# A change to a kernel

A Trainium2 kernel in raw Bass. Each change is traced through the code before it is run; then its result is given, and at the end why.

## The inputs

The reference program's inputs, by name, type and shape:

~~~text
L0_attn_hidden_states: float32 [4, 512, 512]
L0_attn_Wq: float32 [512, 2048]
L0_attn_Wk: float32 [512, 2048]
L0_attn_Wv: float32 [512, 2048]
L0_attn_Wo: float32 [2048, 512]
L0_attn_bo: float32 [512]
L0_ffn_gate_w: float32 [8, 512]
L0_ffn_gate_proj_w: float32 [8, 256, 512]
L0_ffn_up_proj_w: float32 [8, 256, 512]
L0_ffn_down_proj_w: float32 [8, 512, 256]
L0_c: float32 [4, 512]
L0_wmod: float32 [512, 3072]
L1_attn_W_in: float32 [1024, 512]
L1_attn_W_out: float32 [512, 1024]
L1_attn_A_theta: float32 [2, 512, 16]
L1_attn_B_real: float32 [2, 512, 16]
L1_attn_B_imag: float32 [2, 512, 16]
L1_attn_C_real: float32 [2, 512, 16]
L1_attn_C_imag: float32 [2, 512, 16]
L1_attn_norm_w: float32 [512]
L1_ffn_w_gate: float32 [512, 2048]
L1_ffn_w_up: float32 [512, 2048]
L1_ffn_w_down: float32 [2048, 512]
L1_c: float32 [4, 512]
L1_wmod: float32 [512, 3072]
~~~

## The kernel

This version passes the check below. Parts that the changes do not touch are left out, as marked.

~~~python
import math
from contextlib import ExitStack
import concourse.bass as bass
from concourse import mybir
F32 = mybir.dt.float32
F32R = mybir.dt.float32r
BF16 = mybir.dt.bfloat16
I32 = mybir.dt.int32
U32 = mybir.dt.uint32
ALU = mybir.AluOpType
ACT = mybir.ActivationFunctionType
AX_X = mybir.AxisListType.X
P = 128
NB = 4
S = 512
H = 512
NT = S // P
NC = H // P
# ... lines 19 to 32 left out
ROW_KIND = {(0, SB): R_SB0, (0, CB): R_CB0, (0, GAT): R_GA0, (0, GBT): R_GB0, (1, SA): R_Q1, (1, CA): R_P1, (1, GAT): R_R1, (1, GBT): R_GB1}
MOD_PARTS = [(0, GAT), (0, SB), (0, CB), (0, GBT), (1, GAT), (1, SA), (1, CA), (1, SB), (1, CB), (1, GBT)]
# ... lines 35 to 38 left out
X0_AT, X0_COUNT = (0, 1, 0, 0), (16, 16, 32, 48)
ROW_LOADS = {"A": -32 * (GA - 1), "D": 32}
CAP = NB * S
MT = P
# ... lines 43 to 51 stand in the diff
        return j
    return (g - 1) * (NSA + NSE) + (NSA + j if j < 3 else 2 * NSA - 1)
def split_e_at(g, j):
    return (g - 1) * (NSA + NSE) + (2 * NSA + j)
# ... lines 56 to 91 left out
def plan_ring():
    at, n = {("ln", 0, 0, 0): 0, ("ln", 0, 0, 1): 2}, 4
    size = {"tail": NT, "ln": NC // 2, "mod": 1, "rt": 1, "pf": 1}
    for stage, groups in (("A", GA), ("B", 0), ("C", 1), ("D", GD)):
        for part in FRONT + BACK if stage == "B" else []:
            at[part] = n
            n += size[part[0]]
        for g in range(groups):
            for b in range(NB):
# ... lines 101 to 110 left out
                for part in parts:
                    at[part] = n
                    n += size[part[0]]
    at[("tail", "D", GD - 1, 3)] = n
    return at
RING = plan_ring()
# ... lines 117 to 145 left out
    for b in range(NB):
        step_c(b)
    grouped(step_d, GD)
    epi()
# ... lines 150 to 156 stand in the diff
            return ctx.enter_context(nc.sbuf_tensor(name, shape, dt))
        def sem(name):
            return ctx.enter_context(nc.semaphore(name))
        x = sb("x", [P, NB * NT, H])
        stage = sb("stage", [P, 2, 1024])
        tmp = sb("tmp", [P, 2, S])
        row = sb("row", [P, 2, H])
        xnb = sb("xnb", [P, NT * HP])
        xn = xnb[:, 0:NT * H].rearrange("p (t n) -> p t n", t=NT)
        ident = sb("ident", [P, P])
        modc = sb("modc", [P, 4, 2, NC, NB])
        scT = sb("scT", [P, 2, NC, NB])
        cTs = sb("cTs", [P, 2, NC, NB])
        kcoef = sb("kcoef", [P, 8])
        st6 = sb("st6", [P, NT, 6])
        mv = sb("mv", [P, NT, 2])
        ve = sb("ve", [P, NT])
        tiny = sb("tiny", [P, 1])
        na = sb("na", [P, NT])
# ... lines 176 to 182 stand in the diff
        gwr = sb("gwr", [P, NC, 8])
        m4 = sb("m4", [P, 2, NT])
        mark = sb("mark", [1, len(MOD_PARTS)])
        def shared(makers):
            outs = []
            for maker in makers:
                with ExitStack() as part:
                    outs.append(maker(lambda name, shape, dt=F32: part.enter_context(
                        nc.sbuf_tensor(name, shape, dt))))
# ... lines 192 to 201 stand in the diff
            return a("W1a", [P, 4096], F32R), a("W2", [P, 4096], F32R), a("w2_pad", [P, 16]), a("W1b", [P, 4096], F32R)
        def over_w2(a):
            return a("before_xw", [P, 4096]), a("xw", [P, 2, NT, H])
        def over_mods(a):
            return a("before_mw", [P, 4096]), a("mw", [P, NC * H]), a("prow", [NB, 4, H])
        def over_x0(a):
            return a("before_x0", [P, 4096]), a("x0", [P, 2, NT, H])
        def over_h1(a):
            return a("before_h1", [P, 6144]), a("h1", [P, NT, HP])
        ((W1a, W2, _, W1b), WB, (_, xw), (_, mw, prow), (_, x0), (_, h1)) = shared(
            [weights, lambda a: a("WB", [P, 2, 2, 3072], F32R), over_w2, over_mods, over_x0, over_h1])
        hold2 = sb("hold2", [P, 12304])
        def over_pro(a):
            return a("before_wm", [P, 2064]), a("wm", [P, 2, NC * H])
        def over_a(a):
            return (a("kt", [P, 2, 2, 256], F32R), a("vt", [P, 2, 2, 2, VW], F32R), a("qt", [P, 2, 2, S], F32R),
                    a("ot", [P, 2, 2, S], F32R), a("kvb", [P, 2, 2, P], F32R), a("rr", [P, 2, S]),
                    a("bor", [P, H]), a("colrow", [NB, H]))
        def over_ot(a):
# ... lines 221 to 233 stand in the diff
        wo = W1b[:, 2048:4096].rearrange("p (s c n) -> p s c n", s=2, c=2)
        esp = W2[:, :].rearrange("p (x s n) -> p x s n", x=2, s=2)
        M = M_[:, :].rearrange("p (s c n) -> p s c n", s=2, c=NC)
        gud = [w[:, :].rearrange("p (r s u c n) -> p r s u c n", r=2, s=2, u=2, c=NC) for w in (W1a, W1b)]
        wdd = W2[:, :].rearrange("p (s r n) -> p s r n", s=2, r=4)
        yn = [ct[:, 0, :], ct[:, 1, :], cs[:, 0, :], cs[:, 1, :]]
        hb = [xnb[:, :].rearrange("p (t n) -> p t n", t=NT), h1[:, :, :], h2[:, 0, :, :], h2[:, 1, :, :]]
# ... lines 241 to 249 left out
        pmask, base, desc = scratch(0, NT + 1, 8), scratch(40, 8), scratch(48, 8)
# ... lines 251 to 253 left out
        th, si, alt = scratch(208, 16), scratch(224, TABW), scratch(264, 8)
        ev, sv, pv = scratch(272, TABW), scratch(312, TABW), scratch(352, TABW)
        tri = scratch(392, 8, 8)
        gate_, gp = scratch(456, TABW, 7), scratch(736, TABW, 7)
        cmp = scratch(736, 8, 16)
        lg, pe8, c8, sel = scratch(456, NT, 8), scratch(488, NT, 8), scratch(520, NT, 8), scratch(552, 2, NT, 8)
        def xn_of(k, b):
            if k == 1:
                return hb[b][:, :, 3:3 + H]
# ... lines 263 to 268 left out
        mod_row = [colrow[:, :] if r is None else prow[:, r, :] for r in ROW_OF]
# ... lines 270 to 272 left out
        bank = [ctx.enter_context(nc.psum_tensor(f"bank{i}", [P, 512], F32)) for i in range(8)]
        TAIL = bank[2:4]
# ... lines 275 to 345 left out
        at_hi = sem("b_act_hi")
        at_lo = sem("b_act_lo")
        dn_full = sem("b_down_full")
        y_evac = sem("b_slot_out_weighted")
# ... lines 350 to 357 stand in the diff
        m_full = sem("m_full")
        m_hi = sem("m_hi")
        m_lo = sem("m_lo")
        y_full = sem("c_y_full")
# ... lines 362 to 366 left out
        d_silu = sem("d_silu_done")
        d_h = sem("d_h_done")
        d_abs = sem("d_abs_done")
        d_sp = sem("d_sparsify_chain")
# ... lines 371 to 376 stand in the diff
        def _(sp):
            sp.dma_start(cTs[:, :, :, :], cT).then_inc(c_loaded, 16)
            def mod_load(i):
# ... lines 380 to 409 left out
            def zero_rows(g, b):
                sp.wait_ge(zero_ready, 1)
                dst = hs_d[bass.ds(((g - 1) * NB + b) * ZERO_ROWS, ZERO_ROWS), :]
                sp.dma_start(dst.rearrange("(p r) n -> p (r n)", p=P).rearrange("p (k m) -> p k m", k=8),
                             bor[:, 0:ZW].unsqueeze(1).to_broadcast([P, 8, ZW])).then_inc(zero_done, 16)
            def load_x_again(b):
# ... lines 416 to 418 left out
                else:
                    sp.wait_ge(ring_done, RING[("tail", "A", GA - 1, {2: 0, 3: 2}[b])] + NT)
                sp.dma_start(x0[:, X0_AT[b], :, :], x_in[b].rearrange("(t p) n -> p t n", p=P)) \
# ... lines 422 to 430 stand in the diff
                    sp.wait_ge(pj_full, 6 * NB * GA)
                    sp.wait_ge(ring_done, RING[("tail", *LAST_A)] + NT)
                elif e == 1:
# ... lines 434 to 436 left out
                else:
                    end = sp.value_load(tab[0:1, TAB_END, e - 2:e - 1], min_val=1, max_val=SLOTS)
# ... lines 439 to 441 left out
            def mrow_load(b):
# ... lines 443 to 448 left out
                for k, kind in enumerate((R_CB0, R_SB0)):
                    sp.dma_start(mrow[:, k, :], rows_d[kind, b, :].partition_broadcast(P)).then_inc(bmrow_full, 16)
# ... lines 451 to 453 left out
            def pro():
                for part in (SA, CA):
                    sp.dma_start(wm[:, part, :], wmod0[part]).then_inc(wm_loaded[part], 16)
# ... lines 457 to 461 left out
                sp.dma_start(bor[:, :], bo.partition_broadcast(P)).then_inc(bo_loaded, 16)
# ... lines 463 to 515 left out
            def slots():
                sp.wait_ge(tab_ready, 1)
                load_expert(2)
                for i in range(8):
                    sp.dma_start(mst[:, i, :], winout[i]).then_inc(m_loaded, 16)
                load_expert(3)
                wd_slice(0, 0)
                wd_slice(0, 1)
# ... lines 524 to 533 stand in the diff
                    wd_slice(0, 2)
                    wd_slice(0, 3)
            def step_d(g, b):
                if b == 0:
# ... lines 538 to 555 left out
        def _(pe):
# ... lines 557 to 560 left out
            def hcol(c, b, t):
                return lambda s: hT[:, s, c, b * S + t * P:b * S + (t + 1) * P]
            def hrow(c, b):
                return lambda s: hT[:, s, c, b * S:(b + 1) * S]
# ... lines 565 to 568 left out
            def par_of(stage, g, b, t):
                base = RING[("tail", stage, g if isinstance(g, int) else 1, b)]
                return (base + t) % 2
# ... lines 572 to 585 left out
            def router(b):
# ... lines 587 to 590 left out
                for t in range(NT):
                    for c in range(NC):
                        last = pe.matmul(o[:, t * 8:(t + 1) * 8],
                                         hF[:, c, b * S + t * P:b * S + (t + 1) * P], gwr[:, c, :],
                                         start=c == 0, stop=c == NC - 1)
                last.then_inc(ring_full, 1)
            def prefix(b):
# ... lines 598 to 602 left out
                for t in range(NT):
                    last = pe.matmul(o[:, (t + 1) * 8:(NT + 1) * 8], ones[:, :],
                                     pmask[:, t:t + 1, :].to_broadcast([P, NT - t, 8]), start=False, stop=t == NT - 1,
# ... lines 606 to 629 left out
            def pro():
# ... lines 631 to 633 left out
                for part in (SA, CA):
                    pe.wait_ge(wm_loaded[part], 16)
                    mod_product(bank[part], wm[:, part, :], 0).then_inc(mrow_full, 1)
                for part in (SA, CA):
                    pe.wait_ge(mrow_copied, part + 1)
                    mod_columns(bank[6 + part], prow[:, part, :]).then_inc(col_full, 1)
# ... lines 640 to 768 left out
            def down(i):
                pe.wait_ge(at_lo, i + 1)
                if i >= 2:
                    pe.wait_ge(y_evac, i - 1)
# ... lines 773 to 789 left out
            def back():
                pe.wait_ge(m_scaled, 8)
                for half, banks in ((0, (0, 1)), (1, (4, 5))):
                    if half == 0:
                        pe.wait_ge(s_p, SLOTS)
# ... lines 795 to 803 left out
            def step_c(b):
                need_h(2, b)
                if b == 0:
                    pe.wait_ge(m_lo, 4)
                    pe.wait_ge(y_evac, SLOTS)
# ... lines 809 to 856 left out
        def _(act):
            def load_row(stage_, g, b):
                kind = {"A": R_GA0, "D": R_GB1}[stage_]
                if b == 0 and isinstance(g, int) and g == (GA - 1 if stage_ == "A" else 0):
                    act.wait_ge(row_stored[kind], 16)
# ... lines 862 to 944 left out
            def out_hi(s, pair):
                act.wait_ge(o_num, s * 2 + (pair - 1))
                act.activation(ot[:, HI, pair, :], num[:, pair, :], ACT.Copy).then_inc(o_hi, 1)
            def num_out(s, pair):
# ... lines 949 to 953 left out
                act.activation(num[HD:P, pair, :], low[HD:P, :], ACT.Copy).then_inc(n_out, 1)
            def step_a(g, b):
# ... lines 956 to 992 left out
                for pair in range(2):
# ... lines 994 to 996 left out
                    act.activation(qt[:, HI, pair, :], bank[pair][:, :], ACT.Relu).then_inc(pj_hi, 1)
# ... lines 998 to 1004 left out
                kv = bank[4][:, 0:2 * VW].rearrange("p (a n) -> p a n", a=2)
                for lo in (0, HD):
                    q, other = slice(lo, lo + HD), slice(HD - lo, P - lo)
                    act.activation(kvb[q, HI, :, q], kv[q, :, q], ACT.Copy)
                    ins = act.activation(kvb[q, HI, :, other], kv[q, :, P:P + 1].to_broadcast([HD, 2, HD]), ACT.Copy)
# ... lines 1010 to 1029 left out
            def slots():
                def rows_hi(i):
# ... lines 1032 to 1034 left out
                    act.activation(hts[:, i % 2, HI, :, :], bank[4][:, :].rearrange("p (c n) -> p c n", c=NC), ACT.Copy) \
                        .then_inc(th_hi, 1)
                def silu(i):
# ... lines 1038 to 1040 left out
                    act.activation(sgs[:, i % 2, :].rearrange("p (k n) -> p k n", k=2),
                                   bank[i % 2][:, :].rearrange("p (k u n) -> p k u n", k=2, u=2)[:, :, 0, :], ACT.Silu) \
                        .then_inc(s_silu, 1)
                def act_hi(i):
# ... lines 1045 to 1047 left out
                    act.activation(at[:, i % 2, HI, :, :], bank[5][:, 0:2 * MT].rearrange("p (k n) -> p k n", k=2), ACT.Copy) \
                        .then_inc(at_hi, 1)
                def rows_load(i):
                    if i >= 3:
                        act.wait_ge(th_full, i - 2)
                        act.wait_ge(sm_done, i - 2)
                    at_ = act.value_load(tab[0:1, TAB_ROW, i:i + 1], min_val=0, max_val=HS_ROWS - MT)
                    act.dma_start(hg[:, i % 3, :], hs_d[bass.ds(at_, MT), :]).then_inc(hg_full[i % 3], 16)
# ... lines 1056 to 1062 left out
                for i in range(SLOTS):
                    if i >= 1:
                        act_hi(i - 1)
                    if i + 1 < SLOTS:
                        rows_hi(i + 1)
                    silu(i)
                    if i + 4 < SLOTS:
                        rows_load(i + 4)
                    if 16 <= i < 24:
                        if i == 16:
                            act.wait_ge(m_loaded, 16 * 8)
                        act.activation(mst[:, i - 16, 512:1024], mst[:, i - 16, 512:1024], ACT.Copy,
                                       scale=kcoef[:, i - 16:i - 15]).then_inc(m_scaled, 1)
                act_hi(SLOTS - 1)
            def back():
                crows(0, 0)
                crows(1, 0)
                for half, banks in ((0, (0, 1)), (1, (4, 5))):
                    act.wait_ge(m_full, half + 1)
                    for j in range(2):
                        act.activation(M[:, HI, 2 * half + j, :], bank[banks[j]][:, :], ACT.Copy).then_inc(m_hi, 1)
                ln_out((2, 0), 0)
# ... lines 1085 to 1089 left out
            def step_c(b):
# ... lines 1091 to 1094 left out
                for t in range(NT):
# ... lines 1096 to 1101 left out
                    act.activation(sqj[:, :], bank[YB[n % 6]][:, :], ACT.Square,
# ... lines 1103 to 1108 left out
            def step_d(g, b):
# ... lines 1110 to 1113 left out
                def absolute(r):
# ... lines 1115 to 1120 left out
                    act.activation(ab4[:, r, :], hh[:, r, :], ACT.Abs).then_inc(d_abs, 1)
                for r in range(4):
# ... lines 1123 to 1127 left out
                    act.activation(hh[:, r, :], bank[r % 2][:, :], ACT.Silu).then_inc(d_silu, 1)
# ... lines 1129 to 1144 left out
                for r in range(4):
                    act.wait_ge(d_sp, s * NSP + (NSP - 3 + r))
                    act.activation(ad[:, r, HI, :], hh[:, r, :], ACT.Copy).then_inc(d_hi, 1)
# ... lines 1148 to 1154 left out
        def _(dve):
# ... lines 1156 to 1159 left out
            def seq(ins, which):
                chain[which] += 1
                link(ins, {"ln": ln_chain, "p": pchain, "rt": rt_chain}[which], chain[which])
# ... lines 1163 to 1212 left out
            def apply_rows(b):
# ... lines 1214 to 1219 left out
                if b == 0:
                    dve.wait_ge(id_ready, 4)
# ... lines 1222 to 1231 left out
            def gated(b):
# ... lines 1233 to 1236 left out
                for t in range(NT):
                    dve.tensor_tensor(xg[:, t, :], xg[:, t, :], crow[:, 0, :], ALU.mult).then_inc(pq_mul, 1)
                for t in range(NT):
                    dve.wait_ge(pq_mul, NT * b + t + 1)
                    dve.tensor_tensor(xg[:, t, :], xg[:, t, :], crow[:, 1, :], ALU.add).then_inc(pq_sum, 1)
            def routing_constants():
                dve.wait_ge(split_done, BASE_D)
                seq(dve.memset(pmask[:, NT, :], 0.0), "rt")
                seq(dve.tensor_scalar(base, iota8[:, :], float(CAP), None, ALU.mult), "rt")
                seq(dve.tensor_scalar(desc, iota8[:, :], -1.0, 8.0, ALU.mult, ALU.add), "rt")
                seq(dve.memset(si[0:1, 0:1], 0.0), "rt")
                size = 1
                while size < TABW:
                    more = min(size, TABW - size)
                    seq(dve.tensor_scalar(si[0:1, size:size + more], si[0:1, 0:more], float(size), None, ALU.add), "rt")
                    size += more
                seq(dve.tensor_scalar(th[0:1, :], si[0:1, 0:16], float(MT), None, ALU.mult), "rt")
# ... lines 1254 to 1258 left out
            def logits(b):
# ... lines 1260 to 1265 left out
                seq(dve.tensor_reduce(m4[:, 0, :], lg[:, :, :], AX_X, ALU.max), "rt")
                dve.tensor_tensor(lg[:, :, :], lg[:, :, :], m4[:, 0, :].unsqueeze(2).to_broadcast([P, NT, 8]),
                                  ALU.subtract).then_inc(rt_sub, 1)
            def choice(b):
                def wide(v):
                    return v.unsqueeze(2).to_broadcast([P, NT, 8])
                tt = dve.tensor_tensor
                low = desc.unsqueeze(1).to_broadcast([P, NT, 8])
                dve.wait_ge(rt_exp, b + 1)
                seq(dve.tensor_reduce(m4[:, 0, :], pe8[:, :, :], AX_X, ALU.add), "rt")
                seq(dve.reciprocal(m4[:, 1, :], m4[:, 0, :]), "rt")
                seq(tt(pe8[:, :, :], pe8[:, :, :], wide(m4[:, 1, :]), ALU.mult), "rt")
                for k in range(2):
                    seq(dve.tensor_reduce(vv[:, k, :], pe8[:, :, :], AX_X, ALU.max), "rt")
                    seq(tt(c8[:, :, :], pe8[:, :, :], wide(vv[:, k, :]), ALU.is_ge), "rt")
                    seq(tt(c8[:, :, :], c8[:, :, :], low, ALU.mult), "rt")
                    seq(dve.tensor_reduce(mm, c8[:, :, :], AX_X, ALU.max), "rt")
                    seq(tt(sel[:, k, :, :], low, wide(mm), ALU.is_equal), "rt")
# ... lines 1284 to 1289 left out
                seq(tt(hb[b][:, :, 0:HP:HP - 1].rearrange("p t k -> p k t"), vv, rden.unsqueeze(1).to_broadcast([P, 2, NT]), ALU.mult), "rt")
            def positions(b):
# ... lines 1292 to 1294 left out
                seq(dve.tensor_tensor(rk, TAIL[n % 2][:, 0:NT * 8].rearrange("p (t e) -> p t e", t=NT),
                                      base.unsqueeze(1).to_broadcast([P, NT, 8]), ALU.add), "rt")
                dve.tensor_tensor(base, base, TAIL[n % 2][:, NT * 8:(NT + 1) * 8], ALU.add).then_inc(ring_read, 1)
                for k in range(2):
                    seq(dve.tensor_tensor(prod[:, k, :, :], sel[:, k, :, :], rk, ALU.mult), "rt")
                seq(dve.tensor_reduce(posf, prod, AX_X, ALU.add), "rt")
# ... lines 1301 to 1303 left out
            def slot_table():
                def one(v):
                    return v[0:1]
                tt = dve.tensor_tensor
                dve.wait_ge(ring_read, RING[("pf", NB - 1)] + 1)
                seq(dve.scalar_tensor_tensor(out=one(cnt), in0=iota8[0:1, :], scalar=-float(CAP), in1=one(base),
                                             op0=ALU.mult, op1=ALU.add), "rt")
                seq(tt(one(cmp), one(cnt).unsqueeze(2).to_broadcast([1, GE, 16]),
                       one(th).unsqueeze(1).to_broadcast([1, GE, 16]), ALU.is_gt), "rt")
                seq(dve.tensor_reduce(one(tl), one(cmp), AX_X, ALU.add), "rt")
                seq(tt(one(tri), one(tri), one(tl).unsqueeze(1).to_broadcast([1, GE, GE]), ALU.mult), "rt")
                seq(dve.tensor_reduce(one(endv), one(tri), AX_X, ALU.add), "rt")
                wide = [1, TABW, GE - 1]
                seq(tt(one(gate_), one(si).unsqueeze(2).to_broadcast(wide),
                       endv[0:1, 0:GE - 1].unsqueeze(1).to_broadcast(wide), ALU.is_ge), "rt")
                seq(dve.tensor_reduce(one(ev), one(gate_), AX_X, ALU.add), "rt")
                for weight, total in ((tl, sv), (alt, pv)):
# ... lines 1321 to 1326 stand in the diff
                seq(dve.tensor_scalar(tab[:, TAB_ROW, :], one(sv), float(MT), None, ALU.mult), "rt")
                seq(dve.tensor_copy(tab[:, TAB_W, :], one(ev)), "rt")
                seq(dve.tensor_copy(tab[:, TAB_BUF, :], one(pv)), "rt")
                dve.tensor_copy(tab[:, TAB_END, 0:GE], one(endv)).then_inc(tab_ready, 1)
            def pro():
# ... lines 1332 to 1334 left out
                dve.memset(vt[:, :, HI, :, P:VW].bitcast(F32), 1.0)
                dve.memset(vt[:, :, LO, :, P:VW].bitcast(F32), 0.0).then_inc(aconst, 1)
# ... lines 1337 to 1339 left out
                for part in (SA, CA):
                    dve.wait_ge(mrow_full, part + 1)
                    dve.tensor_copy(prow[:, part, :], bank[part][0:NB, :]).then_inc(mrow_copied, 1)
                for part in (SA, CA):
                    dve.wait_ge(col_full, part + 1)
                    dve.tensor_scalar(modc[:, 0, part, :, :],
                                      bank[6 + part][:, 0:16].rearrange("p (c b) -> p c b", c=NC),
# ... lines 1347 to 1349 left out
                for c in range(NC):
                    dve.wait_ge(h_hi, c + 1)
                    dve.tensor_tensor(hT[:, LO, c, 0:S], tmp[:, c % 2, :], hT[:, HI, c, 0:S].bitcast(F32),
# ... lines 1353 to 1386 left out
            def tail_evac(stage_, g, b, t):
# ... lines 1388 to 1396 left out
                if ts == "A" and not (isinstance(tg, int) and tg == GA - 1):
# ... lines 1398 to 1400 left out
                    if isinstance(tg, int) and tg == 0 and tb < NB - 1:
                        if t == 0 and tb == 0:
                            dve.wait_ge(bo_loaded, 16)
                        dve.tensor_tensor(xt, TAIL[par][:, :], bor[:, :], ALU.add).then_inc(ring_read, 1)
# ... lines 1405 to 1419 left out
            def invert(s, pair, halves=(0, 1)):
                dve.wait_ge(n_out, s * 2 + (pair - 1))
                for half in halves:
                    h = slice(half * 256, (half + 1) * 256)
                    dve.reciprocal(rr[:, pair, h], rr[:, pair, h]).then_inc(r_rec, 1)
# ... lines 1425 to 1432 left out
            def step_a(g, b):
# ... lines 1434 to 1437 left out
                for t in range(NT):
# ... lines 1439 to 1441 left out
                    dve.tensor_tensor(vt[:, t % 2, LO, :, 0:P],
                                      bank[t % 2][:, 256:512].rearrange("p (a n) -> p a n", a=2),
                                      vt[:, t % 2, HI, :, 0:P].bitcast(F32), ALU.subtract).then_inc(pj_lo, 1)
# ... lines 1445 to 1471 left out
                for pair in range(2):
                    dve.wait_ge(pj_hi, s * 6 + (5 + pair))
                    dve.scalar_tensor_tensor(out=qt[:, LO, pair, :], in0=bank[pair][:, :], scalar=0.0,
                                             in1=qt[:, HI, pair, :].bitcast(F32), op0=ALU.max,
# ... lines 1476 to 1481 left out
                kv = bank[4][:, 0:2 * VW].rearrange("p (a n) -> p a n", a=2)
                for lo in (0, HD):
                    q, other = slice(lo, lo + HD), slice(HD - lo, P - lo)
                    dve.tensor_tensor(kvb[q, LO, :, q], kv[q, :, q], kvb[q, HI, :, q].bitcast(F32), ALU.subtract)
                    last = dve.tensor_tensor(kvb[q, LO, :, other], kv[q, :, P:P + 1].to_broadcast([HD, 2, HD]),
                                             kvb[q, HI, :, other].bitcast(F32), ALU.subtract)
# ... lines 1488 to 1491 left out
                if first and b == 3:
                    tuple_coefficients()
                    dve.wait_ge(acc_begun, 1)
                    dve.memset(bor[:, :], 0.0).then_inc(zero_ready, 1)
# ... lines 1496 to 1519 left out
            def slots():
                def rows_lo(i):
                    dve.wait_ge(th_hi, i + 1)
                    dve.tensor_tensor(hts[:, i % 2, LO, :, :], bank[4][:, :].rearrange("p (c n) -> p c n", c=NC),
                                      hts[:, i % 2, HI, :, :].bitcast(F32), ALU.subtract).then_inc(th_lo, 1)
                def product(i):
# ... lines 1526 to 1528 left out
                    dve.tensor_tensor(pps[:, i % 2, :].rearrange("p (k n) -> p k n", k=2),
                                      sgs[:, i % 2, :].rearrange("p (k n) -> p k n", k=2),
                                      bank[i % 2][:, :].rearrange("p (k u n) -> p k u n", k=2, u=2)[:, :, 1, :],
                                      ALU.mult).then_inc(s_p, 1)
                def act_lo(i):
                    dve.wait_ge(at_hi, i + 1)
                    dve.tensor_tensor(at[:, i % 2, LO, :, :], bank[5][:, 0:2 * MT].rearrange("p (k n) -> p k n", k=2),
                                      at[:, i % 2, HI, :, :].bitcast(F32), ALU.subtract).then_inc(at_lo, 1)
# ... lines 1537 to 1553 stand in the diff
                    if i >= 1:
                        act_lo(i - 1)
                    if i + 1 < SLOTS:
                        rows_lo(i + 1)
# ... lines 1558 to 1561 left out
                act_lo(SLOTS - 1)
                weighted(SLOTS - 1)
            def back():
                stats((2, 0), range(NT))
                ln_apply(2, 0)
                for half, banks in ((0, (0, 1)), (1, (4, 5))):
                    for j in range(2):
                        m = 2 * half + j
                        dve.wait_ge(m_hi, m + 1)
                        dve.tensor_tensor(M[:, LO, m, :], bank[banks[j]][:, :], M[:, HI, m, :].bitcast(F32),
# ... lines 1572 to 1576 left out
            def step_c(b):
# ... lines 1578 to 1581 left out
                seq(dve.tensor_scalar(ve[:, :], ssum[:, :], 1.0 / H, EPS_RMS, ALU.mult, ALU.add), "ln")
                inv_sqrt()
                dve.wait_ge(crow_full[2], 16 * (b + 1))
                for t in range(NT):
# ... lines 1586 to 1588 left out
                    dve.scalar_tensor_tensor(out=yn[n % 4], in0=bank[YB[n % 6]][:, :],
                                             scalar=rstd[:, t:t + 1], in1=crow[:, 2, :], op0=ALU.mult,
# ... lines 1591 to 1593 left out
            def step_d(g, b):
# ... lines 1595 to 1599 left out
                for r in range(4):
                    dve.wait_ge(du_full, s * 4 + (r + 1))
                    dve.wait_ge(d_silu, s * 4 + (r + 1))
                    dve.tensor_tensor(hh[:, r, :], hh[:, r, :], bank[4 + r % 2][:, :], ALU.mult).then_inc(d_h, 1)
# ... lines 1604 to 1613 left out
                c01, c23, fa, fb, fs, ft = (fl[:, i, :] for i in range(6))
# ... lines 1615 to 1618 left out
                op(tt(mx[:, :], a[0], a[1], ALU.max))
# ... lines 1620 to 1656 left out
        def _(pool):
# ... lines 1658 to 1664 left out
            def split_a(g, j):
                w, at = ((W1a, 0), (W1a, 1024), (W1b, 0), (W1b, 2048))[j]
                off = (2048, 2048, 1024, 1024)[j]
                wsplit(split_a_at(g, j), j, w[:, at + off:at + off + 1024], w[:, at:at + 1024])
            def split_e(g, j):
                wsplit(split_e_at(g, j), j, esp[:, j % 2, LO, :], esp[:, j % 2, HI, :])
            def split_d(g, j):
                n = split_d_at(g, j)
                if j < 4:
                    w, at = (W1a, W1a, W1b, W1b)[j], (j % 2) * 2048
                    wsplit(n, j, w[:, at + 1024:at + 2048], w[:, at:at + 1024])
                else:
                    at = (j - 4) * 1024
                    wsplit(n, j, W2[:, 2048 + at:2048 + at + 1024], W2[:, at:at + 1024])
            def passed(n):
                pool.wait_ge(ring_done, n)
                pool.wait_ge(ring_read, n + 1)
                pool.memset(mark[:, 0:1], 0.0).then_inc(ring_done, 1)
            def ln_out(ln, half):
# ... lines 1684 to 1686 left out
                for i in range(2):
# ... lines 1688 to 1692 left out
                    hs = slice(b * S, (b + 1) * S)
                    lo_part(hT[:, LO, c, hs], tmp[:, n % 2, :], hT[:, HI, c, hs]).then_inc(ring_done, 1)
# ... lines 1695 to 1702 left out
            def add_tail(tail, n0):
                ts, tg, tb = tail
                key = RING[("tail", ts, tg if isinstance(tg, int) else 1, tb)]
                for t in range(NT):
                    if ts == "A" and not (isinstance(tg, int) and tg == GA - 1):
                        pool.wait_ge(ring_done, n0 + t)
                        pool.wait_ge(ring_read, n0 + (t + 1))
                        pool.tensor_tensor(mark[:, 2:3], mark[:, 0:1], mark[:, 1:2], ALU.add).then_inc(ring_done, 1)
# ... lines 1711 to 1723 left out
            def pro():
                pool.memset(ident[:, :], 0.0).then_inc(zeroed, 1)
                pool.wait_ge(zeroed, 1)
                pool.affine_select(out=ident[:, :], in_=ident[:, :], compare_op=ALU.not_equal, fill=1.0, base=0,
# ... lines 1728 to 1738 stand in the diff
                chained(pool.memset(ones[:, :], 1.0))
                pool.wait_ge(gw_loaded, 16)
                pool.affine_select(out=upper[:, :], in_=ones[:, :], compare_op=ALU.is_gt, fill=0.0, base=0,
                                   pattern=[[1, P]], channel_multiplier=-1).then_inc(routing_consts, 1)
# ... lines 1743 to 1754 left out
            def mod_out(g, b, place):
                for i, use in mod_uses(g, b, place):
# ... lines 1757 to 1764 left out
                    else:
                        pool.memset(mark[:, i:i + 1], 0.0).then_inc(ring_done, 1)
            def mod_rows(g, b):
                for i in MOD_FINISH[b]:
                    kind, v = ROW_KIND[MOD_PARTS[i]], mod_row[i]
                    pool.wait_ge(ring_done, RING[("mod", i, "col" if MOD_PARTS[i] in COL_KIND else "row")] + 1)
                    if kind == R_GB1:
                        pool.wait_ge(row_stored[R_R1], 16)
                    if kind in (R_GA0, R_GB0, R_R1, R_GB1):
                        gate(v)
                    elif kind == R_Q1:
                        chained(pool.tensor_tensor(v, v, prow[:, GATE1, :], ALU.mult))
                    elif kind == R_CB0:
                        chained(pool.tensor_scalar(v, v, 1.0, None, ALU.add))
                    elif kind == R_P1:
                        chained(pool.tensor_scalar(v, v, 1.0, None, ALU.add))
                        chained(pool.tensor_tensor(v, v, prow[:, GATE1, :], ALU.mult))
                    if kind == R_R1:
# ... lines 1783 to 1786 left out
                    pool.dma_start(rows_d[kind], v).then_inc(row_stored[kind], 16)
            def scatter(b):
# ... lines 1789 to 1792 left out
                places = hs_d.rearrange("r n -> (r n)").unsqueeze(1)
                for t in range(NT):
                    for k in range(2):
                        n = b * NT + t
                        pool.indirect_dma_start(out=places[:, :],
                                                out_offset=bass.IndirectOffsetOnAxis(ap=pos[:, k, n:n + 1], axis=0),
                                                in_=hb[b][:, t, k:k + HP - 1], in_offset=None).then_inc(sc_done[b], 16)
            def step_a(g, b):
# ... lines 1801 to 1819 left out
                if first:
                    if b == 3:
# ... lines 1822 to 1824 left out
                        for t in range(NT):
                            last = pool.tensor_copy(x[:, 3 * NT + t, :], bor[:, :])
# ... lines 1827 to 1845 left out
                passed(RING[("rt", 3)])
                passed(RING[("pf", 3)])
                scatter(3)
            def slots():
# ... lines 1850 to 1876 stand in the diff
                    ln_out((2, b), 1)
                    gated_add(b)
            def step_c(b):
                ln = layernorms("C", 0, b)
# ... lines 1881 to 1893 left out
            def step_d(g, b):
# ... lines 1895 to 1902 left out
                for r in range(4):
# ... lines 1904 to 1906 left out
                    lo_part(ad[:, r, LO, :], hh[:, r, :], ad[:, r, HI, :]).then_inc(d_lo, 1)
# ... lines 1908 to 1913 left out
def kernel(**inputs):
# ... lines 1915 to 1922 left out
    kv = np.concatenate([wk, wv], axis=3).transpose(2, 0, 1, 3).reshape(GA, P, 2, 1024)
    wa = np.concatenate([kv, wq.transpose(2, 0, 1, 3).reshape(GA, P, 1, 1024),
                         a["L0_attn_Wo"].reshape(GA, 2, P, H).transpose(0, 2, 1, 3).reshape(GA, P, 1, 1024)], axis=2)
    def up(w):
        return w.reshape(GE, 2, P, NC, P).transpose(0, 4, 1, 3, 2)
    gu_ = np.stack([up(a["L0_ffn_gate_proj_w"]), up(a["L0_ffn_up_proj_w"])], axis=3).reshape(GE, P, 2048)
    dn_ = a["L0_ffn_down_proj_w"].reshape(GE, H, 2, P).transpose(0, 3, 2, 1).reshape(GE, P, 1024)
    wbe = np.concatenate([gu_, dn_], axis=2)
    def cols(w):
        return w.reshape(NC, P, GD, P, 4).transpose(2, 1, 4, 0, 3)
    gud_ = np.stack([cols(a["L1_ffn_w_gate"]), cols(a["L1_ffn_w_up"])], axis=3).reshape(GD, P, 4, 1024)
    dnd_ = a["L1_ffn_w_down"].reshape(GD, P, 4, H).reshape(GD, P, 2, 1024)
    wdn = np.concatenate([gud_, dnd_], axis=2)
    winout = np.concatenate([a["L1_attn_W_in"].reshape(8, P, H),
                             a["L1_attn_W_out"].T.reshape(8, P, H)], axis=2)
    coef = np.stack([a[f"L1_attn_{n}"].reshape(8, P, DS).transpose(1, 0, 2)
                     for n in ("A_theta", "B_real", "B_imag", "C_real", "C_imag")], axis=1)
    cT = np.stack([a[f"L{i}_c"].T.reshape(NC, P, NB).transpose(1, 0, 2) for i in range(2)], axis=1)
    wmods = [a[f"L{i}_wmod"].reshape(NC, P, 6, H).transpose(2, 1, 0, 3).reshape(6, P, NC * H) for i in range(2)]
# ... lines 1942 to 1954 left out
~~~

## The check

Each version is built for the chip and then run in the instruction-level simulator with its race detector on. The run must end, and the outputs must be finite and agree with the reference within bounds. A version can fail by a data race, a semaphore race, a deadlock, NaN or inf, wrong values, a read of memory that it has not written, or a refusal by the build. The simulator fills memory that was never written with NaN and refuses most reads of bytes that still belong to an earlier tile. The race detector takes semaphore waits and drains, with what follows from them, as order. Queue order serves between TensorE's matmuls and transposes, except in the row-tile case below; on another engine it does not order a compute instruction's write after an earlier compute instruction's read, whatever the distance. It also counts as data races, when nothing orders them, two engines on one PSUM bank and 32-partition quadrant, reads included; two matmuls from different row tiles of one tiling mode into one bank and quadrant; and two Pool instructions in which different Q7 cores both read or both write the same 16 partitions, the cores being counted from each operand's start partition. A wait on an engine's compute instruction covers its earlier compute instructions. Most reads of SBUF or PSUM bytes last written under another tensor's name are refused, padding included.

## Change 1, to the kernel above

~~~diff
--- before.py
+++ after.py
@@ -43,9 +43,11 @@
 SLOTS = (2 * NB * S + GE * (MT - 1)) // MT
 HS_ROWS = GE * CAP + NB * S
 ZERO_ROWS = HS_ROWS // (4 * (GA - 2))
-TAB_ROW, TAB_W, TAB_BUF, TAB_END = range(4)
+TAB_ROW, TAB_W, TAB_BUF, TAB_END, TAB_FIRST = range(5)
 TABW = 40
 HP = H + 4
+NY = 3
+SPARE = NY * P
 ZW = ZERO_ROWS // P * HP // 8
 def split_a_at(g, j):
     if isinstance(g, int) and g == 0:
@@ -150,7 +152,7 @@
 def build(nc, x_in, wa, wbe, wdn, winout, coef, cT, wmod0, wmod1, gwT, bo, norm_w, out, rows_d_):
     rows_d = nc.dram_tensor("mod_rows_d", (N_ROWS, NB, H), F32, kind="Internal").ap()
     hs_d = nc.dram_tensor("hs_d", (HS_ROWS, HP), F32, kind="Internal").ap()
-    u_d = nc.dram_tensor("u_d", (P + NB * S, H), F32, kind="Internal").ap()
+    u_d = nc.dram_tensor("u_d", (SPARE + NB * S, H), F32, kind="Internal").ap()
     ws_d = nc.dram_tensor("ws_d", (GE, P, 2, 3072), F32, kind="Internal").ap()
     with ExitStack() as ctx:
         def sb(name, shape, dt=F32):
@@ -176,7 +178,7 @@
         rstd = sb("rstd", [P, NT])
         ssum = sb("ssum", [P, NT])
         pos = sb("pos", [P, 2, NB * NT], I32)
-        idc = sb("idc", [P, NB * NT + 1, 2], I32)
+        idc = sb("idc", [P, NB * NT + NY, 2], I32)
         upper = sb("upper", [P, P])
         ones = sb("ones", [P, P])
         iota8 = sb("iota8", [P, 8])
@@ -192,10 +194,9 @@
             return outs
         def over_hT(a):
             return (a("hg", [P, 3, HP]), a("hts", [P, 2, 2, NC, MT], F32R), a("sgs", [P, 2, 256]),
-                    a("pps", [P, 2, 256]), a("at", [P, 2, 2, 2, MT], F32R), a("yt", [P, 2, H]),
-                    a("mst", [P, 8, 1024]), a("tab", [1, 4, TABW], I32),
-                    a("gbt", [P, 2, H]), a("sm", [P, 4, 4]))
-        (hT, hF, (hg, hts, sgs, pps, at, yt, mst, tab, gbt, sm)) = shared(
+                    a("pps", [P, 2, 256]), a("at", [P, 2, 2, 2, MT], F32R),
+                    a("mst", [P, 8, 1024]), a("tab", [1, 5, TABW], I32), a("sm", [P, 4, 4]))
+        (hT, hF, (hg, hts, sgs, pps, at, mst, tab, sm)) = shared(
             [lambda a: a("hT", [P, 2, NC, NB * S], F32R), lambda a: a("hF", [P, NC, NB * S]), over_hT])
         hold1 = sb("hold1", [P, 16384])
         def weights(a):
@@ -221,13 +222,15 @@
             return a("before_num", [P, 5136]), a("num", [P, 2, S])
         def over_front(a):
             return a("h2", [P, 2, NT, HP])
+        def over_slots(a):
+            return a("before_yt", [P, 4128]), a("yt", [P, NY, H]), a("gbt", [P, NY, H])
         def over_c(a):
             return (a("M_", [P, 4096], F32R), a("crow", [P, 3, H]), a("sqj", [P, S], BF16),
                     a("ct", [P, 2, S]), a("cs", [P, 2, S]))
         def over_d(a):
             return (a("hh", [P, 4, S]), a("mx", [P, S]), a("fl", [P, 6, S], BF16), a("ad", [P, 4, 2, S], F32R))
-        ((_, wm), (kt, vt, qt, ot, kvb, rr, bor, colrow), (_, num), h2, (M_, crow, sqj, ct, cs),
-         (hh, mx, fl, ad)) = shared([over_pro, over_a, over_ot, over_front, over_c, over_d])
+        ((_, wm), (kt, vt, qt, ot, kvb, rr, bor, colrow), (_, num), h2, (_, yt, gbt), (M_, crow, sqj, ct, cs),
+         (hh, mx, fl, ad)) = shared([over_pro, over_a, over_ot, over_front, over_slots, over_c, over_d])
         hold3 = sb("hold3", [P, 9232])
         wkv = W1a[:, :].rearrange("p (s c n) -> p s c n", s=2, c=NC)
         wq = W1b[:, 0:2048].rearrange("p (s c n) -> p s c n", s=2, c=NC)
@@ -350,8 +353,9 @@
         id_ready = sem("token_numbers_ready")
         ud_stored = sem("b_sum_begun")
         sm_done = sem("b_slot_tokens_copied")
-        gb_full = [sem(f"b_slot_gates_gathered{i}") for i in range(2)]
-        us_done = sem("b_slot_out_added")
+        gb_full = [sem(f"b_slot_gates_gathered{i}") for i in range(NY)]
+        us_done = [sem(f"b_slot_out_added{i}") for i in range(NY)]
+        turn = sem("b_slot_turn")
         x_back = [sem(f"b_x_loaded{b}") for b in range(NB)]
         m_loaded = sem("m_loaded")
         m_scaled = sem("m_scaled")
@@ -371,6 +375,8 @@
         d_hi = sem("d_act_hi")
         d_lo = sem("d_act_lo")
         out_stored = sem("out_stored")
+        def added(i):
+            return 16 * (i // NY + 1)
         block = ctx.enter_context(nc.Block())
         NSP = 17
         @block.sync
@@ -422,9 +428,10 @@
                     .then_inc(x0_loaded[X0_AT[b]], 16)
             def begin_sum(b):
                 if b == 0:
-                    sp.dma_start(u_d[0:P, :], bor[:, :]).then_inc(ud_stored, 16)
+                    sp.dma_start(u_d[0:SPARE, :].rearrange("(k p) n -> p k n", p=P),
+                                 bor[:, :].unsqueeze(1).to_broadcast([P, NY, H])).then_inc(ud_stored, 16)
                 sp.wait_ge(ring_done, RING[("tail", "A", GA - 1, b)] + NT)
-                sp.dma_start(u_d[P + b * S:P + (b + 1) * S, :].rearrange("(t p) n -> p t n", p=P),
+                sp.dma_start(u_d[SPARE + b * S:SPARE + (b + 1) * S, :].rearrange("(t p) n -> p t n", p=P),
                              x[:, b * NT:(b + 1) * NT, :]).then_inc(ud_stored, 16)
             def load_expert(e):
                 if e == 0:
@@ -524,10 +531,11 @@
                 for e in range(4, GE):
                     load_expert(e)
             def back():
-                sp.wait_ge(us_done, 16 * SLOTS)
+                for i in range(SLOTS - NY, SLOTS):
+                    sp.wait_ge(us_done[i % NY], added(i))
                 for b in range(NB):
                     sp.dma_start(x[:, b * NT:(b + 1) * NT, :],
-                                 u_d[P + b * S:P + (b + 1) * S, :].rearrange("(t p) n -> p t n", p=P)) \
+                                 u_d[SPARE + b * S:SPARE + (b + 1) * S, :].rearrange("(t p) n -> p t n", p=P)) \
                         .then_inc(x_back[b], 16)
             def step_c(b):
                 if b == 2:
@@ -1321,6 +1329,7 @@
                     seq(tt(one(gp), one(gate_), weight[0:1, 0:GE - 1].unsqueeze(1).to_broadcast(wide), ALU.mult), "rt")
                     seq(dve.tensor_reduce(one(total), one(gp), AX_X, ALU.add), "rt")
                 seq(tt(one(sv), one(si), one(sv), ALU.subtract), "rt")
+                seq(dve.tensor_scalar(tab[:, TAB_FIRST, :], one(sv), 0.0, 16.0, ALU.is_equal, ALU.mult), "rt")
                 seq(dve.scalar_tensor_tensor(out=one(sv), in0=one(ev), scalar=float(CAP // MT), in1=one(sv),
                                              op0=ALU.mult, op1=ALU.add), "rt")
                 seq(dve.tensor_scalar(one(ev), one(ev), 1.0, 16.0, ALU.add, ALU.mult), "rt")
@@ -1537,17 +1546,17 @@
                 def tokens(i):
                     dve.wait_ge(hg_full[i % 3], 16 * (i // 3 + 1))
                     if i >= 4:
-                        dve.wait_ge(us_done, 16 * (i - 3))
+                        dve.wait_ge(us_done[(i - 4) % NY], added(i - 4))
                     dve.tensor_tensor(sm[:, i % 4, 0:1], hg[:, i % 3, 0:1], hg[:, i % 3, HP - 1:HP], ALU.add)
                     dve.tensor_tensor(sm[:, i % 4, 1:3].bitcast(I32), hg[:, i % 3, 1:3].bitcast(I32),
-                                      idc[:, NB * NT, :], ALU.max).then_inc(sm_done, 1)
+                                      idc[:, NB * NT + i % NY, :], ALU.max).then_inc(sm_done, 1)
                 def weighted(i):
                     dve.wait_ge(dn_full, i + 1)
-                    dve.wait_ge(gb_full[i % 2], 16 * (i // 2 + 1))
-                    if i >= 2:
-                        dve.wait_ge(us_done, 16 * (i - 1))
-                    dve.scalar_tensor_tensor(out=yt[:, i % 2, :], in0=bank[6 + i % 2][:, :], scalar=sm[:, i % 4, 0:1],
-                                             in1=gbt[:, i % 2, :], op0=ALU.mult, op1=ALU.mult).then_inc(y_evac, 1)
+                    dve.wait_ge(gb_full[i % NY], 16 * (i // NY + 1))
+                    if i >= NY:
+                        dve.wait_ge(us_done[i % NY], added(i - NY))
+                    dve.scalar_tensor_tensor(out=yt[:, i % NY, :], in0=bank[6 + i % 2][:, :], scalar=sm[:, i % 4, 0:1],
+                                             in1=gbt[:, i % NY, :], op0=ALU.mult, op1=ALU.mult).then_inc(y_evac, 1)
                 rows_lo(0)
                 tokens(0)
                 for i in range(SLOTS):
@@ -1728,11 +1737,11 @@
                                    pattern=[[-1, P]], channel_multiplier=1).then_inc(const_ready, 1)
                 pool.dma_start(gwr[:, :, :], gwT).then_inc(gw_loaded, 16)
                 last = NB * NT
-                pool.iota(idc[:, 0:last, 0], pattern=[[P, last]], base=P, channel_multiplier=1).then_inc(id_ready, 1)
+                pool.iota(idc[:, 0:last, 0], pattern=[[P, last]], base=SPARE, channel_multiplier=1).then_inc(id_ready, 1)
                 pool.iota(idc[:, 0:last, 1], pattern=[[1, NB], [0, NT]], base=R_GB0 * NB, channel_multiplier=0) \
                     .then_inc(id_ready, 1)
-                pool.iota(idc[:, last, 0:1], pattern=[[0, 1]], base=0, channel_multiplier=1).then_inc(id_ready, 1)
-                pool.iota(idc[:, last, 1:2], pattern=[[0, 1]], base=0, channel_multiplier=0).then_inc(id_ready, 1)
+                pool.iota(idc[:, last:last + NY, 0], pattern=[[P, NY]], base=0, channel_multiplier=1).then_inc(id_ready, 1)
+                pool.iota(idc[:, last:last + NY, 1], pattern=[[0, NY]], base=0, channel_multiplier=0).then_inc(id_ready, 1)
                 split_a(0, 2)
                 split_a(0, 3)
                 chained(pool.memset(mark[:, :], 0.0))
@@ -1850,27 +1859,35 @@
                 gates = rows_d.rearrange("k b n -> (k b) n")
                 def gather_gates(i):
                     pool.wait_ge(sm_done, i + 1)
-                    if i >= 2:
-                        pool.wait_ge(y_evac, i - 1)
-                    pool.indirect_dma_start(out=gbt[:, i % 2, :], out_offset=None, in_=gates[:, :],
+                    if i >= NY:
+                        pool.wait_ge(y_evac, i - NY + 1)
+                    pool.indirect_dma_start(out=gbt[:, i % NY, :], out_offset=None, in_=gates[:, :],
                                             in_offset=bass.IndirectOffsetOnAxis(
-                                                ap=sm[:, i % 4, 2:3].bitcast(I32), axis=0)).then_inc(gb_full[i % 2], 16)
+                                                ap=sm[:, i % 4, 2:3].bitcast(I32), axis=0)).then_inc(gb_full[i % NY], 16)
                 def add_out(i):
+                    if i > NY:
+                        first = pool.value_load(tab[0:1, TAB_FIRST, i:i + 1], min_val=0, max_val=16)
+                    for j in range(max(0, i - NY + 1), i):
+                        pool.wait_ge(us_done[j % NY], added(j) if j < NY else first + (added(j) - 16))
+                        turns[0] += 1
+                        pool.tensor_tensor(mark[:, 3:4], mark[:, 1:2], mark[:, 2:3], ALU.add).then_inc(turn, 1)
+                        pool.wait_ge(turn, turns[0])
                     pool.wait_ge(y_evac, i + 1)
-                    pool.wait_ge(us_done, 16 * i) if i > 0 else pool.wait_ge(ud_stored, 16 * (NB + 1))
                     pool.indirect_dma_start(out=u_d[:, :],
                                             out_offset=bass.IndirectOffsetOnAxis(
                                                 ap=sm[:, i % 4, 1:2].bitcast(I32), axis=0),
-                                            in_=yt[:, i % 2, :], in_offset=None,
-                                            compute_op=ALU.add).then_inc(us_done, 16)
+                                            in_=yt[:, i % NY, :], in_offset=None,
+                                            compute_op=ALU.add).then_inc(us_done[i % NY], 16)
+                turns = [0]
                 for stored in (row_stored[R_GA0], row_stored[R_GB0]):
                     pool.wait_ge(stored, 16)
+                pool.wait_ge(ud_stored, 16 * (NB + 1))
                 gather_gates(0)
                 gather_gates(1)
                 for i in range(SLOTS):
-                    add_out(i)
                     if i + 2 < SLOTS:
                         gather_gates(i + 2)
+                    add_out(i)
             def back():
                 for b in range(2):
                     ln_out((2, b), 0)
~~~

### Trace

1. The hunks, in order.
- Constants: `TAB_FIRST`, `NY = 3`, `SPARE = 384`.
- `u_d` gains 256 rows, and `idc` gains two columns.
- `over_hT` loses `yt` and `gbt`; `tab` grows to 5 rows.
- New `over_slots` in the hold3 space: `before_yt` 4128 words, `yt` [P,3,H], `gbt` [P,3,H].
- Semaphores: `gb_full` ×3, `us_done` ×3, `turn`; helper `added(i)`.
- `begin_sum` zeroes three spare blocks; SP `back` waits for the last three adds.
- `slot_table` writes `TAB_FIRST`.
- `tokens` and `weighted` index by `% NY`.
- The iotas use base `SPARE` and fill three spare columns.
- Pool `slots`: gather depth 3, conditional waits in `add_out`, and the gather moves ahead of the add.

2. Sizes. SLOTS = (4096 + 8·127)//128 = 39 with GE = 8, which fits TABW = 40. `over_slots` takes 4128 + 1536 + 1536 = 7200 words, under hold3's 9232. `over_hT` shrinks. Four semaphores are added; the full count is not printed.

3. Spare ids. `idc[:, last:last + NY, 0]` with pattern `[[P, NY]]` gives k·128 + p, so 0..383. Real tokens start at 384, so `ALU.max` still selects the real id, and zeroed rows select spare block i % 3. `id_ready` still receives four increments. `u_d` has 384 + 2048 rows, and both `begin_sum` and the reload use `SPARE`. The zero source is `bor` broadcast over k, with p leading on both sides, and the SBUF side steps no partition in a later dim. Closed.

4. `TAB_FIRST`. It is written after `tt(one(sv), one(si), one(sv), ALU.subtract)`, while `sv` is still the index inside the expert, and before the next line overwrites `sv`. Every operand is [1, 40], and the `seq` chain orders it. Value: 16 where a new expert begins, else 0. Does Pool read it after the write? Pool has passed `pool.wait_ge(sm_done, i + 1)`, and DVE makes those increments after `slot_table`, so that wait covers the table.

5. `add_out`, by hand.
- i = 0: no loop; `ud_stored` was waited before.
- i = 1: `us_done[0] >= 16`.
- i = 3: j = 1, 2, both full.
- i = 4: j = 2 full; j = 3 waits for `us_done[0] >= first + 16`, that is 16 or 32.
- i = 20: j = 18 waits for `us_done[0] >= first + 96`, j = 19 for `us_done[1] >= first + 96`.

With first = 0 the adds of i−1 and i−2 may be in flight. Can they share rows? Slots of one expert hold distinct tokens, and padding goes to different spare blocks. If i−2 belongs to an earlier expert, then slot i−1 was a first slot and waited for it in full. Slot i−3 is covered by DVE's `us_done[i % NY] >= added(i - NY)` before `y_evac`. An accumulate beside another on the same bytes loses a write, as the Trainium skill warns on DMA, but here the rows differ.

6. Semaphore meaning. Add i+3 follows `y_evac` i+4, which follows `us_done[i % 3] >= added(i)`, so one DMA at a time is in flight per semaphore and partial increments of two DMAs do not mix. The gathers behave the same through `y_evac, i - NY + 1`. No wait is ambiguous.

7. `turn`. It reads `mark` columns 1 and 2 and writes column 3. Earlier `mark` writes, the prologue's `chained` memset aside, carry `ring_done`, which `passed` waits on. Each trip waits for its own `turn`, so a later memset of `mark` cannot meet a pending read. All operands are on partition 0, one Q7 core. Closed.

8. Deadlock from the moved gather? At i = 5, `gather_gates(7)` waits for `sm_done >= 8` and `y_evac >= 5`. `tokens(7)` needs `us_done[0] >= added(3)`, and add 3 was already issued. `weighted(4)` needs gather 4, issued at i = 2, and add 1. Nothing needs add 5, so no cycle appears on the printed lines. At the end, i = 37 and 38 skip the gather.

9. `sm` and `gbt` reuse. `tokens(i)` waits for add i−4 before it rewrites `sm[:, i % 4]`. `gbt[i % 3]` is refilled only after `y_evac` i−2, when `weighted(i - 3)` has read it. Holds.

10. What did the new address of `yt` and `gbt` hold before? `num` starts at 5136 over the second half of `ot`, which places `ot` at 4112..6160; `kvb` and `rr` follow. `yt` is 4128..5664 and `gbt` 5664..7200; `h2` ends at 4128. The first gather follows scatter 3, which follows `passed(RING[("pf", 3)])`. The last stage A readers lie behind that ring. Entry is covered.

11. What comes afterwards at that address? `over_c` has `M_` at 0..4096 and `crow` at 4096..5632: `crow[0]` 4096..4608, `crow[1]` 4608..5120. `yt[0]` is 4128..4640 and `yt[1]` 4640..5152. So `crow[0]` lies on `yt[0]`, and `crow[1]` on `yt[1]`. Before the change `yt` was in the hT space, so this pair did not exist.

12. Who orders the two? On ACT, `slots` ends with `act_hi(SLOTS - 1)`, and `back` begins with `crows(0, 0)` and `crows(1, 0)`, ahead of the `m_full` waits. At that point `at_hi` 39 has just been issued; `at_lo` 39, `down(38)`, `weighted(38)` and `add_out(38)` come after it. The adds of 36 (from `yt[0]`) and 37 (from `yt[1]`) are Pool DMAs that may not have finished reading SBUF. DVE's waits reach only add 34 at `weighted(37)` and add 35 at `weighted(38)`. The first waits covering adds 36 to 38 unconditionally are SP's in `back`: `sp.wait_ge(us_done[i % NY], added(i))`.

13. Could the body of `crows` close it? It is left out. It cannot wait directly on `us_done`, which became a list while no ACT line changed. `y_evac` would show only that `yt` was written, not that the DMA had read it. Only something behind SP's reload, such as `x_back`, would order it. The calls stand before `m_full` and before `ln_out`, the place of a prefetch. No printed line supplies the order.

14. The other overlaps. Among them, `gbt` against `sqj`, `ct` and `cs`: those are written in `step_c`, and `gbt`'s last read is `weighted(38)`; PE waits for `y_evac, SLOTS` in `step_c`. `M` ends at 4096, below `yt`. These close.

15. Weighing. The conditional add protocol holds. The forecast is a data race at the handover from slots to `back`: the `crow` load on the ACT queue overwrites `yt` words that the last accumulating DMAs read, with no printed wait between. The remaining doubt is the unseen body of `crows`.

Verdict before the run: it fails with a data race (chance of passing: 30 in 100).

### Result

The version failed with a data race.

~~~text
RaceCondition: Single-core race (core 0)
WRITE(crow) without proper synchronization with prior op READ(yt) that updates b_slot_out_added0 to 208, but this WRITE only waited on b_slot_out_added0 >= 192. Both are SDMA packets (numbered per (queue, engine) ring, over the whole run, in the order their producers registered them): prior is packets on SWDGE queue 0 (qPoolDynamic) engines 0,1,2,3,4,5,6,7,8,9,10,11,12,13,14,15 (#117 on engine 0); current is packets on HWDGE queue of Activation (qActDynamicHW) engines 0,1,2,3,4,5,6,7,8,9,10,11,12,13,14,15 (#47 on engine 0): different DMA queues, and nothing but a waited semaphore orders packet [cut]
Prior Instruction I-17668 :  PL DMACopy out=[dt.float32@u_d_set:[[512, 2432], [1, 512]]] in=[dt.float32@yt_set:[[1536, 128], [1, 512]], dt.int32@sm_set+1:[[16, 128], [1, 1]], R[Pool_last_index_17666]] queue=qPoolDynamic mode=Copy oob_is_err=True cce_op=AluOpType.add single_packet=False ant_dge_precooked=False  update:S[b_slot_out_added0]+=16
Current Instruction I-11890 : ACT DMACopy wait:S[mod_row_stored2]>=16 out=[dt.float32@crow_set:[[1536, 128], [1, 512]]] in=[dt.float32@mod_rows_d_set+4096:[[0, 128], [1, 512]]] queue=qActDynamicHW mode=Copy oob_is_err=True cce_op=AluOpType.bypass single_packet=False ant_dge_precooked=True  update:S[crow_full0]+=16
~~~

## Why change 1 failed

Another version passed the same check. Against the failing version:

~~~diff
--- before.py
+++ after.py
@@ -1083,6 +1083,8 @@
                                        scale=kcoef[:, i - 16:i - 15]).then_inc(m_scaled, 1)
                 act_hi(SLOTS - 1)
             def back():
+                for i in range(SLOTS - NY, SLOTS):
+                    act.wait_ge(us_done[i % NY], added(i))
                 crows(0, 0)
                 crows(1, 0)
                 for half, banks in ((0, (0, 1)), (1, (4, 5))):
~~~

The change moves `yt` from the space shared with `hT` to `a("before_yt", [P, 4128]), a("yt", [P, NY, H])`. There `yt[0]` takes words 4128 to 4640, and `crow[0]`, behind the 4096 words of `M_`, takes 4096 to 4608.

The prior read brings `b_slot_out_added0` to 208. Since `added(i)` is `16 * (i // NY + 1)`, that is slot 36, whose add reads `yt[0]`. The current write is ACT's load of `crow`, likely from `crows(0, 0)`. It stands right after `act_hi(SLOTS - 1)` in program order, and what ACT has waited for reaches only 192, which is add 33. Add 36 may still be reading when the load lands. Pool's waits on later adds and SP's in `back` do not order ACT.

The two added lines make ACT wait for 208 on each of the three semaphores (adds 36, 37 and 38) before `crows`. This cures the fault, because the full count means that the DMA has finished.

The deciding rule is the message's: the two packets are on different DMA queues, with only a waited semaphore to order them. The Trainium skill's DMA page agrees that queue placement is no substitute for the completion wait. A chip could therefore add modulation-row values into `u_d` (not run).

The trace in hindsight. The forecast was right. Steps 11 and 12 decided it: the overlap of `crow[0]` with `yt[0]`, and ACT reaching `crows(0, 0)` with no wait on add 36. The message bears out both with 208 against 192.



Step 10 ("The last stage A readers lie behind that ring") and step 13 rested on left-out lines. The result settles the doubt of step 13: ACT's knowledge of `b_slot_out_added0` stops at 192, so the body of `crows` supplies no order for this load. The other version passes with ACT's wait alone added, which also supports steps 5 to 9 in the simulator.

To carry over. When a change moves a buffer into another shared region, list the next tensors laid over its new words, and check that the engine issuing each first write has waited for the full completion count of the last DMAs that read the buffer; a wait on another engine that does not lead to that issue is not enough.
